# A change to a kernel

A Trainium2 kernel in raw Bass for eight cores. Each change is traced through the code before it is run; then its result is given, and at the end why.

## The inputs

From the reference program:

~~~python
kernel_name = 'mk_seq_postln_d1_jaxref_1024_bf22cf'
def setup_inputs(seed: int = 0):
    np.random.seed(seed)
    _w = jnp.asarray
    def _L0_attn_setup():
        import jax, jax.numpy as jnp
        import numpy as np
        HEADS = 16
        HEAD_DIM = 64
        EMB = 1024
        B, S = (4, 2048)
        SCALE = 1.0 / 8.0
        MASK_PENALTY = -50.0
        key = jax.random.key(seed)
        ks = jax.random.split(key, 5)
        x = jax.random.normal(ks[0], (B, S, EMB), dtype=jnp.float32)
        Wq = jax.random.normal(ks[1], (EMB, HEADS * HEAD_DIM), dtype=jnp.float32) * 0.02
        Wk = jax.random.normal(ks[2], (EMB, HEADS * HEAD_DIM), dtype=jnp.float32) * 0.02
        Wv = jax.random.normal(ks[3], (EMB, HEADS * HEAD_DIM), dtype=jnp.float32) * 0.02
        Wr = jax.random.normal(ks[4], (HEADS * HEAD_DIM, EMB), dtype=jnp.float32) * 0.02
        return {'x': x, 'Wq': Wq, 'Wk': Wk, 'Wv': Wv, 'Wr': Wr}
    _L0_attn_in = _L0_attn_setup()
    def _L0_ffn_setup():
        import jax, jax.numpy as jnp
        import numpy as np
        HIDDEN = 1024
        INNER = 4096
        def _weight_quant(w):
            scale = 1.0 / jnp.clip(jnp.mean(jnp.abs(w)), 1e-05)
            wq = jnp.clip(jnp.round(w * scale), -1.0, 1.0) / scale
            return w + jax.lax.stop_gradient(wq - w)
        def _act_quant(x):
            scale = 127.0 / jnp.clip(jnp.max(jnp.abs(x), axis=-1, keepdims=True), 1e-05)
            xq = jnp.clip(jnp.round(x * scale), -128.0, 127.0) / scale
            return x + jax.lax.stop_gradient(xq - x)
        def _bitlinear(x, w):
            return jnp.einsum('bsi,oi->bso', _act_quant(x), _weight_quant(w))
        key = jax.random.key(seed)
        k0, k1, k2, k3 = jax.random.split(key, 4)
        x = jax.random.normal(k0, (4, 2048, HIDDEN), dtype=jnp.float32)
        w_gate = jax.random.normal(k1, (INNER, HIDDEN), dtype=jnp.float32) / np.sqrt(HIDDEN)
        w_up = jax.random.normal(k2, (INNER, HIDDEN), dtype=jnp.float32) / np.sqrt(HIDDEN)
        w_down = jax.random.normal(k3, (HIDDEN, INNER), dtype=jnp.float32) / np.sqrt(INNER)
        return {'x': x, 'w_gate': w_gate, 'w_up': w_up, 'w_down': w_down}
    _L0_ffn_in = _L0_ffn_setup()
    _d = {
        "L0_attn_x": _L0_attn_in["x"],
        "L0_attn_Wq": _L0_attn_in["Wq"],
        "L0_attn_Wk": _L0_attn_in["Wk"],
        "L0_attn_Wv": _L0_attn_in["Wv"],
        "L0_attn_Wr": _L0_attn_in["Wr"],
        "L0_ffn_w_gate": _L0_ffn_in["w_gate"],
        "L0_ffn_w_up": _L0_ffn_in["w_up"],
        "L0_ffn_w_down": _L0_ffn_in["w_down"],
    }
    _x0 = _d["L0_attn_x"]
    _d["L0_attn_x"] = jax.random.normal(jax.random.fold_in(jax.random.key(seed), 1), (16, 2048, 1024), dtype=_x0.dtype)
    del _x0
    return _d
~~~

## The kernel

This version passes the check below. Parts that the changes do not touch are left out, as marked.

~~~python
from contextlib import ExitStack
import numpy as np
import concourse.bass as bass
import concourse.mybir as mybir
from concourse.bass_utils import run_bass_kernel_spmd
F32 = mybir.dt.float32
BF16 = mybir.dt.bfloat16
FP8 = mybir.dt.float8e4
AF = mybir.ActivationFunctionType
ALU = mybir.AluOpType
AX = mybir.AxisListType.X
MAGIC = float(np.float32(3 * 2.0 ** 22))
C_STAB = 16.0
S, D, H, INNER, SEQS = 2048, 1024, 16, 4096, 2
# ... lines 15 to 21 stand in the diff
def spread(units, first, last):
    out, n = {}, last - first + 1
    halves = [(u, hf) for u in units for hf in (0, 1)]
    for i, h in enumerate(halves):
        out.setdefault(first + i * n // len(halves), []).append(h)
    return out
def plan_projections():
    fill = {0: [((0, "v", 1), 0), ((0, "v", 1), 1)],
            1: [((0, w, 1), hf) for w in "kq" for hf in (0, 1)]}
# ... lines 31 to 33 left out
    for m in range(1, NP):
        fill.update(spread([(m, w, c) for c in range(4) for w in "vkq"], NG * m - 11, NG * m + 8))
# ... lines 36 to 42 left out
DONE_IN = {g: [u for u, hf in hs if hf == 1] for g, hs in FILL.items()}
DONE_IN[-1] = [(0, w, 0) for w in "vkq"]
def plan_weights():
    at = {(0, w): -1 for w in "vkq"}
    at.update({(1, w): 7 + i for i, w in enumerate("vkq")})
    for m in range(2, NP):
        at.update({(m, w): NG * (m - 1) + 5 + 2 * i for i, w in enumerate("vkq")})
    return at
W_AT = plan_weights()
# ... lines 52 to 59 stand in the diff
    PREP += [("abs", _m, i) for i in range(32)] + [("gap", _m, i) for i in range(9)]
    PREP += [("q", _m, i) for i in range(32)] + [("gap", _m, i + 9) for i in range(3)]
# ... lines 62 to 68 left out
WR0 = NG * 15 + 9
WR_AT = {WR0 + 3 * b + jt: (b, jt) for b in range(4) for jt in (0, 1)}
EARLY = 4
class Counts:
# ... lines 73 to 78 left out
    def up(self, name, event, by=1):
        self.value[name] = self.value.get(name, 0) + by
        self.at_event[name, event] = self.value[name]
        return by
    def at(self, name, event):
        return self.known[name, event] if self.known else 1
def build(known):
    nc = bass.Bass("TRN2", target_bir_lowering=False, dynamic_dma_scratch_size=1024)
    C = Counts(nc, known)
    def dram(name, shape, dtype, kind):
        return nc.dram_tensor(name, shape, dtype, kind=kind).ap()
    x_in = dram("x", [SEQS, S, D], F32, "ExternalInput")
    xt_in = dram("xt", [SEQS, D, S], F32, "ExternalInput")
# ... lines 92 to 98 stand in the diff
    otl_sc = dram("otl_sc", [SEQS, 128, PAIRS * S], BF16, "Internal")
    wrh_sc = dram("wrh_sc", [128, DC * D], BF16, "Internal")
    wrl_sc = dram("wrl_sc", [128, DC * D], BF16, "Internal")
    r_sc = dram("r_sc", [4, 4, 512], F32, "Internal")
    ri_sc = dram("ri_sc", [4, 2, 512], F32, "Internal")
    tot_sc = dram("tot_sc", [3, 128], F32, "Internal")
    s_bank = [nc.alloc_psum_tensor(f"sbank{i}", [128, 1024], F32).ap() for i in range(2)]
    bank4 = [nc.alloc_psum_tensor(f"bank{i}", [128, 512], F32).ap() for i in range(4, 8)]
    bank = [s_bank[0][:, 0:512], s_bank[0][:, 512:1024], s_bank[1][:, 0:512], s_bank[1][:, 512:1024]] + bank4
# ... lines 108 to 114 stand in the diff
    epsc = fixed("epsc", [128, 1], F32)
    mcol = fixed("mcol", [128, 3], F32)
    scol = fixed("scol", [128, 3], F32)
    acc = fixed("acc", [128, 32], F32)
    accs = fixed("accs", [128, 1], F32)
    mrow = fixed("mrow", [128, 128], F32)
    rsm = fixed("rsm", [128, 4 * 16], F32)
    rsi = fixed("rsi", [128, 4 * 8], F32)
    bn1 = fixed("bn1", [128, 12], F32)
    bn2 = fixed("bn2", [128, 12], F32)
    st1 = fixed("st1", [128, 16], F32)
    st2 = fixed("st2", [128, 16], F32)
    st3 = fixed("st3", [128, 8], F32)
    cg = fixed("cg", [128, NB], F32)
    cu = fixed("cu", [128, NB], F32)
    cd = fixed("cd", [128, NB], F32)
    pmax = fixed("pmax", [128, OT], F32)
    with ExitStack() as esa:
        def pa(name, shape, dtype, **kw):
            return esa.enter_context(nc.sbuf_tensor(name, shape, dtype, **kw)).ap()
        xh, xl = [], []
# ... lines 136 to 142 stand in the diff
        pw = [pa(f"pw{i}", [128, 1024], F32) for i in range(5)]
        pq = pa("pq", [128, 4 * 1024], FP8)
        qh, ql, kh, kl, vh, vl = {}, {}, {}, {}, {}, {}
        for i in (0, 1):
            qh[i], ql[i] = pa(f"qh{i}", [128, S], BF16), pa(f"ql{i}", [128, S], BF16)
            kh[i], kl[i] = pa(f"kh{i}", [128, S], BF16), pa(f"kl{i}", [128, S], BF16)
            vh[i] = pa(f"vh{i}", [128, 16 * 128], BF16, is_transpose_dest=True)
            vl[i] = pa(f"vl{i}", [128, 16 * 128], BF16, is_transpose_dest=True)
            if i == 0:
                vth = [pa(f"vth{j}", [128, 512], BF16) for j in (0, 1)]
                vtl = [pa(f"vtl{j}", [128, 512], BF16) for j in (0, 1)]
# ... lines 154 to 164 stand in the diff
        wrh = pb("wrh", [128, DC * D], BF16)
        wrl = pb("wrl", [128, DC * D], BF16)
        wg = pb("wg", [128, DC * INNER], FP8)
        wu = pb("wu", [128, DC * INNER], FP8)
        zb = [pb(f"zb{i}", [128, D], F32) for i in range(5)]
        obh = [pb(f"obh{i}", [128, D], BF16) for i in range(2)]
        obl = [pb(f"obl{i}", [128, D], BF16) for i in range(2)]
# ... lines 172 to 181 stand in the diff
    def tile_of(g, i):
        n, gi = divmod(g, NG)
        qt, j = GROUPS[gi]
        return n, qt, 2 * j + i
    def two(ap, a):
# ... lines 187 to 202 stand in the diff
                    C["w0" + w], C.up("w0" + w, 0, 16))
            else:
# ... lines 205 to 208 left out
        def transpose_v(n, c):
            par = c % 2
            e.wait_ge(C["pl"], C.at("pl", (n, "v", c)))
            if n >= 2:
                e.wait_ge(C["av"], C.at("av", NG * (n - 1) - 1))
            for dst, src in ((vh, vth), (vl, vtl)):
                e.dma_start_transpose(
# ... lines 216 to 240 stand in the diff
                for hd in (0, 1):
# ... lines 242 to 249 stand in the diff
                    e.dma_start(out=dst[n // 8, :, cs], in_=src[qt % 2]).then_inc(
                        C[f"so{qt % 2}"], C.up(f"so{qt % 2}", (n, qt), 16))
        def prep(k):
            if prep_step(k + 2, "abs", "q", "r"):
                kind, m, i = PREP[k + 2]
                prev = ring_user(k + 2)
                if prev and prev[0] == "abs":
                    e.wait_ge(C["pa"], C.at("pa", prev))
# ... lines 258 to 275 left out
                    C["ts"], C.up("ts", m, 16))
            if prep_step(k - 4, "abs") and PREP[k - 4][2] == 31:
# ... lines 278 to 284 stand in the diff
                e.dma_start(out=wf_sc[m, :, i * 1024:(i + 1) * 1024], in_=pq[:, i % 4 * 1024:i % 4 * 1024 + 1024]).then_inc(
                    C[f"ps{i % 4}"], C.up(f"ps{i % 4}", (m, i), 16))
# ... lines 287 to 310 left out
        e.dma_start(out=mask, in_=mask_in).then_inc(C["mk0"], C.up("mk0", 0, 16))
        staged = None
        load_w(0, "v", None)
# ... lines 314 to 326 stand in the diff
                    staged = (m, w)
            norm(g)
            if g in PREP_NO:
                prep(PREP_NO[g])
            if g == NG * 15:
# ... lines 332 to 335 left out
            if g == NG * 15 + 2:
                e.wait_ge(C["av"], C.at("av", NG * 15 - 1))
                for p in range(4):
                    e.wait_ge(C[f"ps{p}"], C.at(f"ps{p}", (2, 28 + p)))
# ... lines 340 to 343 left out
            if g == NG * 15 + 9:
# ... lines 345 to 348 left out
                load_res(4)
            if g > WR0 and (g - WR0) % 3 == 0 and (g - WR0) // 3 <= 4:
# ... lines 351 to 356 stand in the diff
        for b in range(NB + 1):
            if b == 0:
                for p in (0, 1):
                    e.wait_ge(C[f"so{p}"], C.at(f"so{p}", (15, 2 + p)))
            for half in (0, 1):
                if b < NB:
# ... lines 363 to 369 left out
                if half == 0 and EARLY <= b + 1 < NB:
                    transpose_x(b + 1)
            if 6 <= b + 3 < NB:
                load_ob(b + 3)
            if 5 <= b + 3 < NB:
# ... lines 375 to 377 left out
        for i in range(5):
            e.wait_ge(C[f"ys{i}"], C.at(f"ys{i}", max(b for b in range(NB) if b % 5 == i)))
    def tensor_prog(e):
        def half_unit(u, hf):
            n, w, c = u
            k = UNIT_NO[u]
            if hf == 0:
                if k >= 2:
# ... lines 386 to 394 stand in the diff
                    i = e.matmul(bank[4 + k % 2], wt[w][:, ws], xt[c][:, xs],
                                 start=dh == 0 and wt is wh and xt is xh, stop=dh == 7 and wt is wl)
            if hf == 1:
                i.then_inc(C["pj"], C.up("pj", u))
        def scores(g):
            n, qt, _ = tile_of(g, 0)
            par = n % 2
            if GROUPS[g % NG][1] == 0:
                e.wait_ge(C["pl"], C.at("pl", (n, "q", qt)))
                e.wait_ge(C["pl"], C.at("pl", (n, "k", qt)))
            for i in (0, 1):
                kc = tile_of(g, i)[2]
                a = qk_cols(qt, kc)
                ks = slice(kc * 128, kc * 128 + 128)
                qs = slice(qt * 512 + a, qt * 512 + 512)
                if g:
                    e.wait_ge(C["ex"], C.at("ex", (g - 1, i)))
                for kt, qv in ((kh, qh), (kh, ql), (kl, qh)):
                    for hd in (0, 1):
                        r = slice(64 * hd, 64 * hd + 64)
                        m = e.matmul(s_bank[i][:, 512 * hd + a:512 * hd + 512], kt[par][r, ks], qv[par][r, qs],
                                     start=kt is kh and qv is qh, stop=kt is kl)
                m.then_inc(C["sc"], C.up("sc", (g, i)))
        def values(g):
            n, qt, kc0 = tile_of(g, 0)
            par = n % 2
# ... lines 421 to 429 stand in the diff
                e.wait_ge(C["lo"], C.at("lo", (g, i)))
# ... lines 431 to 450 stand in the diff
                e.wait_ge(C[f"ob{r}"], C.at(f"ob{r}", b))
            if b == 0:
# ... lines 453 to 456 left out
            for pr in range(DC):
                ps = slice(pr * 128, pr * 128 + 128)
                cs = slice(pr * D + jt * 512, pr * D + jt * 512 + 512)
                for ot, wt in ((obh, wrh), (obh, wrl), (obl, wrh)):
# ... lines 461 to 467 stand in the diff
                e.wait_ge(C["wul"], 16)
            for ot in range(OT):
                bg = 2 * (ot % 2)
                if (b, ot) in ((0, 0), (0, 1)):
                    e.wait_ge(C["ex"], C.at("ex", (G_ALL - 1, ot)))
                elif ot >= 2:
                    e.wait_ge(C["hm"], C.at("hm", (b, ot - 2)))
                else:
                    e.wait_ge(C["hm"], C.at("hm", (b - 1, ot + 6)))
                for dh in range(DC):
                    ws = slice(dh * INNER + ot * 512, dh * INNER + ot * 512 + 512)
                    e.matmul(bank[bg], xqt[b % 4][:, dh * 128:dh * 128 + 128], wg[:, ws], start=dh == 0, stop=dh == 7)
# ... lines 480 to 485 stand in the diff
                e.wait_ge(C["oc"], C.at("oc", (15, 3)))
                e.wait_ge(C["rc"], C.at("rc", (15, 3)))
            else:
                e.wait_ge(C["z2"], C.at("z2", (b - 1, 1)))
            for jt in (0, 1):
                for oc in range(OC):
                    if jt == 0 and oc % 16 == 0:
                        e.wait_ge(C[f"ht{oc // 16}"], C.at(f"ht{oc // 16}", b))
                    i = e.matmul(bank[6 + jt], hqt[b % 2][:, oc * 128:oc * 128 + 128],
                                 wd[:, oc * D + jt * 512:oc * D + jt * 512 + 512], start=oc == 0, stop=oc == OC - 1)
                i.then_inc(C["dn"], C.up("dn", (b, jt)))
        e.wait_ge(C["k0"], C.at("k0", "ones"))
        for w in "vkq":
# ... lines 499 to 504 stand in the diff
                half_unit(u, hf)
# ... lines 506 to 509 left out
        for b in range(NB + 1):
# ... lines 511 to 517 stand in the diff
    def scalar_prog(e):
        def unit_high(u):
# ... lines 520 to 526 left out
            else:
                dst = (kh if w == "k" else qh)[n % 2][:, c * 512:(c + 1) * 512]
# ... lines 529 to 540 stand in the diff
                e.activation(wh[w], pf["vkq".index(w)], AF.Copy).then_inc(C["wh"], C.up("wh", (m, w)))
            else:
                e.wait_ge(C["wld"], C.at("wld", (m, w)))
                e.wait_ge(C["pj"], C.at("pj", (m - 1, w, 3)))
                e.activation(wh[w], wst, AF.Copy).then_inc(C["wh"], C.up("wh", (m, w)))
        def exps(g, i):
            n, qt, kc = tile_of(g, i)
            a, ip = qk_cols(qt, kc), (2 * g + i) % 4
            if kc >= 4 * qt:
                e.wait_ge(C["mk"], C.at("mk", (g, i)))
            else:
# ... lines 552 to 567 stand in the diff
                e.wait_ge(C[f"pw{k % 5}"], C.at(f"pw{k % 5}", (kind, m, i)))
                if m and i == 0:
                    e.wait_ge(C["as"], C.at("as", m - 1))
                e.activation(pw[k % 5], pw[k % 5], AF.Abs, accum_out=acc[:, i:i + 1]).then_inc(
                    C["pa"], C.up("pa", PREP[k]))
            if prep_step(k, "q"):
# ... lines 574 to 577 left out
                e.activation(pw[k % 5], pw[k % 5], AF.Identity, bias=magic, scale=scol[:, m:m + 1]).then_inc(
                    C["pa"], C.up("pa", PREP[k]))
            if prep_step(k, "r"):
                kind, m, i = PREP[k]
                e.wait_ge(C[f"pw{k % 5}"], C.at(f"pw{k % 5}", (kind, m, i)))
                if i == 0:
                    for p in range(4):
                        e.wait_ge(C[f"ps{p}"], C.at(f"ps{p}", (2, 28 + p)))
                else:
                    e.wait_ge(C["rs"], C.at("rs", (i - 1, 1)))
                e.activation(rhl[:, 0:1024], pw[k % 5], AF.Copy).then_inc(C["pa"], C.up("pa", PREP[k]))
# ... lines 589 to 591 left out
        def root2(b):
            e.wait_ge(C["v2"], C.at("v2", b))
# ... lines 594 to 599 stand in the diff
                C["xu"], C.up("xu", b))
# ... lines 601 to 606 left out
                    scale_x(b)
# ... lines 608 to 622 stand in the diff
                prep(PREP_NO[g])
            tail(g)
        e.wait_ge(C["k0"], C.at("k0", "cols"))
        for g in range(-1, G_ALL + 1):
            slot(g)
        for b in range(NB + 1):
            for ot in range(OT if b < NB else 0):
                if b == 0:
                    slot(G_ALL + 1 + ot)
# ... lines 632 to 639 stand in the diff
                root1(b + 1)
            for q in range(4 if b < NB else 0):
# ... lines 642 to 645 left out
                if q == 1 and EARLY <= b + 1 < NB:
# ... lines 647 to 649 left out
    def vector_prog(e):
        def unit_low(u):
            n, w, c = u
            b = bank[4 + UNIT_NO[u] % 2]
            cs = slice(c * 512, (c + 1) * 512)
            hi = vth[c % 2] if w == "v" else (kh if w == "k" else qh)[n % 2][:, cs]
# ... lines 656 to 672 stand in the diff
            a, ip = qk_cols(qt, kc), (2 * g + i) % 4
            e.wait_ge(C["ex"], C.at("ex", (g, i)))
# ... lines 675 to 684 stand in the diff
            if n:
                e.wait_ge(C[f"r3{qt}"], C.at(f"r3{qt}", n - 1))
            v = rsm[:, qt * 16:qt * 16 + 16].rearrange("p (h t c) -> p h t c", h=2, t=2)
            o = rsi[:, qt * 8:qt * 8 + 8].rearrange("p (h c) -> p h c", h=2)
            e.tensor_tensor(o, v[:, :, 0, :], v[:, :, 1, :], ALU.add).then_inc(C["ra"], C.up("ra", (n, qt)))
            e.wait_ge(C["ra"], C.at("ra", (n, qt)))
            e.reciprocal(o, o).then_inc(C["rr"], C.up("rr", (n, qt)))
        def prep(k):
            if prep_step(k - 1, "abs") and PREP[k - 1][2] == 31:
                m = PREP[k - 1][1]
                e.wait_ge(C["pa"], C.at("pa", PREP[k - 1]))
                e.tensor_reduce(accs, acc, AX, ALU.add).then_inc(C["as"], C.up("as", m))
# ... lines 697 to 703 stand in the diff
                    C["m2"], C.up("m2", m))
                e.wait_ge(C["m2"], C.at("m2", m))
                e.reciprocal(sc, mc).then_inc(C["ms"], C.up("ms", m))
            if prep_step(k - 1, "q"):
                kind, m, i = PREP[k - 1]
                e.wait_ge(C["pa"], C.at("pa", PREP[k - 1]))
                u = pw[(k - 1) % 5]
                e.tensor_scalar(u, u, MAGIC + 1.0, MAGIC - 1.0, ALU.min, ALU.max).then_inc(
                    C["pc"], C.up("pc", (m, i)))
            if prep_step(k - 1, "r"):
                kind, m, i = PREP[k - 1]
                e.wait_ge(C["pa"], C.at("pa", PREP[k - 1]))
                e.tensor_tensor(rhl[:, 1024:2048], pw[(k - 1) % 5], rhl[:, 0:1024], ALU.subtract).then_inc(
                    C["pr"], C.up("pr", i))
        def residual1(b):
            z = zb[b % 5]
            e.wait_ge(C[f"zx{b % 5}"], C.at(f"zx{b % 5}", b))
            for jt in (0, 1):
                cs = slice(jt * 512, jt * 512 + 512)
                e.wait_ge(C["wr"], C.at("wr", (b, jt)))
                e.tensor_tensor(z[:, cs], bank[4 + jt], z[:, cs], ALU.add).then_inc(C["z"], C.up("z", (b, jt)))
# ... lines 725 to 734 left out
        def norm1(b):
# ... lines 736 to 739 left out
            e.scalar_tensor_tensor(st1[:, 4:5], st1[:, 0:1], -1.0, st1[:, 3:4], ALU.mult, ALU.mult).then_inc(
                C["n1"], C.up("n1", (b, 1)))
            e.wait_ge(C["n1"], C.at("n1", (b, 1)))
            e.tensor_scalar(z, z, st1[:, 3:4], st1[:, 4:5], ALU.mult, ALU.add).then_inc(C["n1"], C.up("n1", (b, 2)))
# ... lines 744 to 750 left out
            for m, col in ((0, cg), (1, cu)):
                e.scalar_tensor_tensor(col[:, b:b + 1], st1[:, 6:7], 1.0 / 127.0, mcol[:, m:m + 1],
                                       ALU.mult, ALU.mult).then_inc(C["cgu"], C.up("cgu", (b, m)))
# ... lines 754 to 756 left out
            e.tensor_scalar(st1[:, 8:9], st1[:, 7:8], 127.0, None, ALU.mult).then_inc(C["sx"], C.up("sx", b))
        def quant_x(b):
# ... lines 759 to 761 left out
            e.tensor_scalar(xq, xu, -MAGIC, None, ALU.add).then_inc(C["xq"], C.up("xq", b))
        def residual2(b):
            z = zb[b % 5]
            for jt in (0, 1):
                cs = slice(jt * 512, jt * 512 + 512)
                e.wait_ge(C["dn"], C.at("dn", (b, jt)))
                e.scalar_tensor_tensor(z[:, cs], bank[6 + jt], cd[:, b:b + 1], z[:, cs], ALU.mult, ALU.add).then_inc(
# ... lines 769 to 775 left out
        def norm2(b):
# ... lines 777 to 780 left out
            e.scalar_tensor_tensor(st2[:, 4:5], st2[:, 0:1], -1.0, st2[:, 3:4], ALU.mult, ALU.mult).then_inc(
                C["n2"], C.up("n2", (b, 1)))
            e.wait_ge(C["n2"], C.at("n2", (b, 1)))
            e.tensor_scalar(z, z, st2[:, 3:4], st2[:, 4:5], ALU.mult, ALU.add).then_inc(C["y2"], C.up("y2", b))
        def scale_h(b):
# ... lines 786 to 794 left out
            e.tensor_scalar(st3[:, 3:4], st3[:, 2:3], 127.0, None, ALU.mult).then_inc(C["sh"], C.up("sh", b))
            e.scalar_tensor_tensor(st3[:, 4:5], st3[:, 1:2], 1.0 / 127.0, cu[:, b:b + 1], ALU.mult, ALU.mult).then_inc(
                C["n3"], C.up("n3", (b, 3)))
            e.wait_ge(C["n3"], C.at("n3", (b, 3)))
            e.tensor_tensor(cd[:, b:b + 1], st3[:, 4:5], mcol[:, 2:3], ALU.mult).then_inc(C["cd"], C.up("cd", b))
        def quant_h(b, q):
            cs = slice(q * 1024, (q + 1) * 1024)
# ... lines 802 to 807 stand in the diff
            for b in range(EARLY):
# ... lines 809 to 815 left out
        def slot(g):
            for u in DONE_IN.get(g - 1, ()):
                unit_low(u)
            if g - 2 in ENDS:
                out_copy(*ENDS[g - 2])
            if 0 <= g < G_ALL:
                masked(g, 0)
# ... lines 823 to 832 stand in the diff
        e.memset(negC, -C_STAB).then_inc(C["k0"], C.up("k0", "negC"))
        e.memset(magic, MAGIC).then_inc(C["k0"], C.up("k0", "magic"))
        e.memset(epsc, 1e-5).then_inc(C["k0"], C.up("k0", "cols"))
        e.memset(ones_bf, 1.0).then_inc(C["k0"], C.up("k0", "ones"))
        e.wait_ge(C["mk0"], 16)
        for g in range(-1, G_ALL + 1):
            slot(g)
        for b in range(NB + 1):
            for ot in range(OT if b < NB else 0):
                if b == 0:
                    slot(G_ALL + 1 + ot)
                hs = h[:, ot * 512:(ot + 1) * 512]
# ... lines 845 to 850 stand in the diff
                e.tensor_reduce(pmax[:, ot:ot + 1], hs, AX, ALU.max, apply_absolute_value=True).then_inc(
                    C["pm"], C.up("pm", (b, ot)))
            early = EARLY <= b + 1 < NB
# ... lines 854 to 856 left out
            if b < NB:
# ... lines 858 to 860 left out
            if b < NB:
# ... lines 862 to 865 left out
            if b < NB:
# ... lines 867 to 871 left out
    def pool_prog(e):
        def w_low(m, w):
# ... lines 874 to 876 left out
            e.tensor_tensor(wl[w], pf["vkq".index(w)] if m == 0 else wst, wh[w], ALU.subtract).then_inc(
                C["wl"], C.up("wl", (m, w)))
        def out_norm(n, qt):
# ... lines 880 to 894 stand in the diff
                e.wait_ge(C["pc"], C.at("pc", (m, i)))
                if m or i >= 4:
                    e.wait_ge(C[f"ps{i % 4}"], C.at(f"ps{i % 4}", (m, i - 4) if i >= 4 else (m - 1, 28 + i)))
                e.tensor_tensor(pq[:, i % 4 * 1024:i % 4 * 1024 + 1024], pw[(k - 2) % 5],
# ... lines 899 to 910 stand in the diff
        blk.scalar(scalar_prog)
# ... lines 912 to 914 left out
def kernel(L0_attn_x, L0_attn_Wq, L0_attn_Wk, L0_attn_Wv, L0_attn_Wr,
# ... lines 916 to 918 left out
    x = np.ascontiguousarray(np.asarray(L0_attn_x, np.float32))
    wp = np.stack([np.asarray(w, np.float32).reshape(DC, 128, PAIRS, 128).transpose(2, 1, 0, 3).reshape(PAIRS, 128, D)
                   for w in (L0_attn_Wq, L0_attn_Wk, L0_attn_Wv)])
    wr = np.asarray(L0_attn_Wr, np.float32).reshape(DC, 128, D).transpose(1, 0, 2).reshape(128, DC * D)
    wf = np.stack([np.asarray(w, np.float32).T.reshape(n, 128, -1).transpose(1, 0, 2).reshape(128, 32 * 1024)
                   for w, n in ((L0_ffn_w_gate, DC), (L0_ffn_w_up, DC), (L0_ffn_w_down, OC))])
# ... lines 925 to 931 stand in the diff
        m["x"] = np.ascontiguousarray(x[2 * core: 2 * core + 2])
        m["xt"] = np.ascontiguousarray(x[2 * core: 2 * core + 2].transpose(0, 2, 1))
        in_maps.append(m)
    res = run_bass_kernel_spmd(nc, in_maps, core_ids=list(range(8)))
    out = np.concatenate([np.asarray(r["y"], np.float32) for r in res.results], axis=0)
    return out.reshape(16, 2048, 1024)
~~~

## The check

Each version is built for the chip and then run in the instruction-level simulator with its race detector on. The run must end, and the outputs must be finite and agree with the reference within bounds. A version can fail by a data race, a semaphore race, a deadlock, NaN or inf, wrong values, a read of memory that it has not written, or a refusal by the build. The simulator fills memory that was never written with NaN and refuses most reads of bytes that still belong to an earlier tile.

## Change 1, to the kernel above

~~~diff
--- before.py
+++ after.py
@@ -15,7 +15,7 @@
 PAIRS, NP, NG = 8, 16, 20
 DC, OC, OT, NB = 8, 32, 8, 32
 G_ALL = NP * NG
-TAIL = 12
+TAIL = 15
 GROUPS = [(qt, j) for qt in range(4) for j in range(2 * qt + 2)]
 LAST_OF = {qt: max(i for i, (t, _) in enumerate(GROUPS) if t == qt) for qt in range(4)}
 ENDS = {n * NG + LAST_OF[qt]: (n, qt) for n in range(NP) for qt in range(4)}
@@ -52,8 +52,8 @@
 W_IN = {}
 for _u, _g in sorted(W_AT.items(), key=lambda t: t[1]):
     W_IN.setdefault(_g, []).append(_u)
-X_IN = {-1: [(0, 0, 0), (0, 0, 1)], 0: [(0, 1, 0), (0, 1, 1)], 1: [(0, 2, 0), (0, 2, 1)], 3: [(0, 3, 0), (0, 3, 1)]}
-X_IN.update({NG * 7 - 4 + 5 * c + hf: [(1, c, hf)] for c in range(4) for hf in (0, 1)})
+X_IN = {g: [(0, c, p) for p in range(4)] for g, c in ((-1, 0), (0, 1), (1, 2), (3, 3))}
+X_IN.update({NG * 7 - 5 + 5 * c + p: [(1, c, p)] for c in range(4) for p in range(4)})
 PREP_SLOTS = list(range(NG, NG * 15))
 PREP = [("gap", 0, 20), ("gap", 0, 21)]
 for _m in range(3):
@@ -92,7 +92,7 @@
     wp_in = dram("wp", [3, PAIRS, 128, D], F32, "ExternalInput")
     wr_in = dram("wr", [128, DC * D], F32, "ExternalInput")
     wf_in = dram("wf", [3, 128, 32 * 1024], F32, "ExternalInput")
-    mask_in = dram("mask", [128, 256], F32, "ExternalInput")
+    mask_in = dram("mask", [128, 128], F32, "ExternalInput")
     y_out = dram("y", [SEQS * S, D], F32, "ExternalOutput")
     wf_sc = dram("wf_sc", [3, 128, 32 * 1024], FP8, "Internal")
     oth_sc = dram("oth_sc", [SEQS, 128, PAIRS * S], BF16, "Internal")
@@ -108,7 +108,7 @@
     o_bank, r_bank = bank[6], bank[7]
     def fixed(name, shape, dtype):
         return nc.alloc_sbuf_tensor(name, shape, dtype).ap()
-    mask = fixed("mask_sb", [128, 256], F32)
+    mask = fixed("mask_sb", [128, 128], F32)
     ones_bf = fixed("ones_bf", [128, 32], BF16)
     negC = fixed("negC", [128, 1], F32)
     magic = fixed("magic", [128, 1], F32)
@@ -136,7 +136,7 @@
         for c in range(4):
             xh.append(pa(f"xh{c}", [128, DC * 512], BF16))
             xl.append(pa(f"xl{c}", [128, DC * 512], BF16))
-        xst = [pa(f"xst{i}", [128, 4 * 512], F32) for i in (0, 1)]
+        xst = [pa(f"xst{i}", [128, 2 * 512], F32) for i in (0, 1)]
         wh = {w: pa("wh" + w, [128, D], BF16) for w in "vkq"}
         wl = {w: pa("wl" + w, [128, D], BF16) for w in "vkq"}
         wst = pa("wst", [128, D], F32)
@@ -154,11 +154,14 @@
         pf = [pa(f"pf{i}", [128, 1024], F32) for i in range(4)]
         plo = [pa(f"plo{i}", [128, 1024], BF16) for i in range(4)]
         ocp = [pa(f"ocp{i}", [128, 512], F32) for i in range(4)]
-        rcp = [pa(f"rcp{i}", [128, 512], F32) for i in range(2)]
+        rcp = pa("rcp", [128, 512], F32)
         rb = [pa(f"rb{i}", [128, 512], F32) for i in range(2)]
         onh = [pa(f"onh{i}", [128, 512], BF16) for i in range(2)]
         onl = [pa(f"onl{i}", [128, 512], BF16) for i in range(2)]
-        onf = pa("onf", [128, 512], F32)
+        acc_v = pa("acc_v", [128, 1024], F32)
+        acc_g = pa("acc_g", [128, 1024], F32)
+        tot = pa("tot", [128, 1024], F32)
+        totl = pa("totl", [128, 1024], BF16)
     with ExitStack() as esb:
         def pb(name, shape, dtype, **kw):
             return esb.enter_context(nc.sbuf_tensor(name, shape, dtype, **kw)).ap()
@@ -172,10 +175,10 @@
         xqt = [pb(f"xqt{i}", [128, D], BF16, is_transpose_dest=True) for i in range(4)]
         xq = pb("xq", [128, D], BF16)
         xu = pb("xu", [128, D], F32)
+        sg = [pb(f"sg{i}", [128, 512], F32) for i in range(2)]
         wd = pb("wd", [128, OC * D], FP8)
         h = pb("h", [128, INNER], F32)
         hq = pb("hq", [128, INNER], BF16)
-        sg = [pb(f"sg{i}", [128, 512], F32) for i in range(2)]
         hqt = [pb(f"hqt{i}", [128, INNER], BF16, is_transpose_dest=True) for i in range(2)]
     def qk_cols(qt, kc):
         return max(0, 128 * (kc - 4 * qt))
@@ -187,16 +190,18 @@
         return ap.rearrange("p (h c) -> p h c", h=2)[:, :, a:512]
     def high_view(i, hd, a):
         return pf[i].bitcast(BF16).rearrange("p (h c two) -> p h c two", h=2, two=2)[:, hd, a:512, 1]
+    def tot_high(hd):
+        return tot.bitcast(BF16).rearrange("p (h c two) -> p h c two", h=2, two=2)[:, hd, :, 1]
     rhl = pq.bitcast(BF16)
     def sync_prog(e):
-        def load_x(s, c, hf):
-            if (s, c) != (0, 0):
-                ps, pc = (s, c - 1) if c else (0, 3)
-                e.wait_ge(C["xl"], C.at("xl", (ps, pc, hf)))
-            e.dma_start(out=xst[hf].rearrange("p (dh t) -> p dh t", dh=4),
-                        in_=xt_in[s].rearrange("(dh p) t -> p dh t", p=128)[:, 4 * hf:4 * hf + 4,
+        def load_x(s, c, p):
+            if (s, c, p) > (0, 0, 1):
+                before = (s, c, p - 2) if p >= 2 else (s, c - 1, p + 2) if c else (0, 3, p + 2)
+                e.wait_ge(C["xl"], C.at("xl", before))
+            e.dma_start(out=xst[p % 2].rearrange("p (dh t) -> p dh t", dh=2),
+                        in_=xt_in[s].rearrange("(dh p) t -> p dh t", p=128)[:, 2 * p:2 * p + 2,
                                                                            c * 512:(c + 1) * 512]
-                        ).then_inc(C[f"xld{hf}"], C.up(f"xld{hf}", (s, c), 16))
+                        ).then_inc(C[f"xld{p % 2}"], C.up(f"xld{p % 2}", (s, c, p), 16))
         def load_w(m, w, prev):
             if m == 0:
                 e.dma_start(out=pf["vkq".index(w)], in_=wp_in["qkv".index(w), 0]).then_inc(
@@ -216,25 +221,25 @@
                     dst[n % 2][:, c * 512:(c + 1) * 512].rearrange("p (blk t) -> p blk t", blk=4),
                     src[par]).then_inc(C[f"vt{par}"], C.up(f"vt{par}", (n, c), 16))
         def norm(g):
-            if g - 3 in ENDS:
-                n, qt = ENDS[g - 3]
+            if g - 6 in ENDS:
+                n, qt = ENDS[g - 6]
                 e.wait_ge(C["rc"], C.at("rc", (n, qt)))
-                e.dma_start(out=r_sc[qt], in_=rcp[qt % 2][0:128:32, :]).then_inc(
+                e.dma_start(out=r_sc[qt], in_=rcp[0:128:32, :]).then_inc(
                     C[f"r1{qt}"], C.up(f"r1{qt}", n, 16))
-            if g - 4 in ENDS:
-                n, qt = ENDS[g - 4]
+            if g - 7 in ENDS:
+                n, qt = ENDS[g - 7]
                 e.wait_ge(C[f"r1{qt}"], C.at(f"r1{qt}", n))
                 e.dma_start(out=rsm[:, qt * 16:qt * 16 + 16].rearrange("p (s c) -> p s c", s=4),
                             in_=r_sc[qt].rearrange("s (p c) -> p s c", c=4)).then_inc(
                     C[f"r2{qt}"], C.up(f"r2{qt}", n, 16))
-            if g - 6 in ENDS:
-                n, qt = ENDS[g - 6]
+            if g - 9 in ENDS:
+                n, qt = ENDS[g - 9]
                 e.wait_ge(C["rr"], C.at("rr", (n, qt)))
                 e.dma_start(out=ri_sc[qt].rearrange("h (p c) -> p h c", c=4),
                             in_=rsi[:, qt * 8:qt * 8 + 8].rearrange("p (h c) -> p h c", h=2)).then_inc(
                     C[f"r3{qt}"], C.up(f"r3{qt}", n, 16))
-            if g - 7 in ENDS:
-                n, qt = ENDS[g - 7]
+            if g - 10 in ENDS:
+                n, qt = ENDS[g - 10]
                 e.wait_ge(C[f"r3{qt}"], C.at(f"r3{qt}", n))
                 if n or qt >= 2:
                     e.wait_ge(C["on"], C.at("on", (n, qt - 2) if qt >= 2 else (n - 1, qt + 2)))
@@ -242,8 +247,8 @@
                     e.dma_start(out=rb[qt % 2][64 * hd:64 * hd + 64, :],
                                 in_=ri_sc[qt, hd:hd + 1, :].broadcast_to([64, 512])).then_inc(
                         C[f"r4{qt % 2}"], C.up(f"r4{qt % 2}", (n, qt), 16))
-            if g - 11 in ENDS:
-                n, qt = ENDS[g - 11]
+            if g - 14 in ENDS:
+                n, qt = ENDS[g - 14]
                 e.wait_ge(C["ol"], C.at("ol", (n, qt)))
                 cs = slice((n % 8) * S + qt * 512, (n % 8) * S + qt * 512 + 512)
                 for dst, src in ((oth_sc, onh), (otl_sc, onl)):
@@ -278,7 +283,7 @@
                 m = PREP[k - 4][1]
                 e.wait_ge(C["ts"], C.at("ts", m))
                 e.dma_start(out=mrow, in_=tot_sc[m:m + 1, :].broadcast_to([128, 128])).then_inc(
-                    C["tl"], C.up("tl", m, 16))
+                    C["ml"], C.up("ml", m, 16))
             if prep_step(k - 3, "q"):
                 kind, m, i = PREP[k - 3]
                 e.wait_ge(C["pp"], C.at("pp", (m, i)))
@@ -314,13 +319,15 @@
         load_x(0, 0, 0)
         load_x(0, 0, 1)
         load_w(0, "k", None)
+        load_x(0, 0, 2)
+        load_x(0, 0, 3)
         load_w(0, "q", None)
         for g in range(-1, G_ALL + TAIL):
             for u in DONE_IN.get(g - 1, ()):
                 if u[1] == "v":
                     transpose_v(u[0], u[2])
-            for s, c, hf in X_IN.get(g + 1, ()) if g + 1 > -1 else ():
-                load_x(s, c, hf)
+            for s, c, p in X_IN.get(g + 1, ()):
+                load_x(s, c, p)
             if g + 1 in W_IN and g >= 0:
                 for m, w in W_IN[g + 1]:
                     load_w(m, w, staged)
@@ -351,6 +358,7 @@
                 load_ob((g - WR0) // 3 + 1)
             if g == G_ALL:
                 e.wait_ge(C["av"], C.at("av", G_ALL - 1))
+                e.wait_ge(C["tt"], C.at("tt", (15, 3)))
                 e.dma_start(out=wd, in_=wf_sc[2]).then_inc(C["wdl"], C.up("wdl", 0, 16))
             if (g - WR0 - 7) % 3 == 0 and 0 <= (g - WR0 - 7) // 3 < 4:
                 transpose_x((g - WR0 - 7) // 3)
@@ -386,9 +394,9 @@
                     e.wait_ge(C["pl"], k - 1)
                 if c == 0:
                     e.wait_ge(C["wl"], C.at("wl", (n, w)))
-            if n % 8 == 0:
-                e.wait_ge(C["xl"], C.at("xl", (n // 8, c, hf)))
             for dh in range(4 * hf, 4 * hf + 4):
+                if n % 8 == 0 and dh % 2 == 0:
+                    e.wait_ge(C["xl"], C.at("xl", (n // 8, c, dh // 2)))
                 ws = slice(dh * 128, dh * 128 + 128)
                 xs = slice(dh * 512, dh * 512 + 512)
                 for wt, xt in ((wh, xh), (wh, xl), (wl, xh)):
@@ -421,9 +429,7 @@
             if kc0 == 0:
                 e.wait_ge(C[f"vt{qt % 2}"], C.at(f"vt{qt % 2}", (n, qt)))
                 if g > 1:
-                    pn, pt = ENDS[g - 1]
-                    e.wait_ge(C["oc"], C.at("oc", (pn, pt)))
-                    e.wait_ge(C["rc"], C.at("rc", (pn, pt)))
+                    e.wait_ge(C["oc"], C.at("oc", ENDS[g - 1]))
             for i in (0, 1):
                 kc = kc0 + i
                 a, ip = qk_cols(qt, kc), (2 * g + i) % 4
@@ -431,20 +437,21 @@
                 first, last = kc == 0, kc == 4 * qt + 3
                 for vt, hi in ((vh, True), (vl, True), (vh, False)):
                     for hd in (0, 1):
-                        e.matmul(o_bank[64 * hd:64 * hd + 64, a:512],
+                        m = e.matmul(o_bank[64 * hd:64 * hd + 64, a:512],
                                  vt[par][:, kc * 128 + 64 * hd:kc * 128 + 64 * hd + 64],
                                  high_view(ip, hd, a) if hi else plo[ip][:, 512 * hd + a:512 * hd + 512],
                                  start=first and vt is vh and hi, stop=last and not hi)
-            for i in (0, 1):
-                kc = kc0 + i
-                a, ip = qk_cols(qt, kc), (2 * g + i) % 4
-                first, last = kc == 0, kc == 4 * qt + 3
-                for hd in (0, 1):
-                    e.matmul(r_bank[64 * hd:64 * hd + 32, a:512], ones_bf, high_view(ip, hd, a),
-                             start=first, stop=last)
-                    m = e.matmul(r_bank[64 * hd + 32:64 * hd + 64, a:512], ones_bf,
-                                 plo[ip][:, 512 * hd + a:512 * hd + 512], start=first, stop=last)
             m.then_inc(C["av"], C.up("av", g))
+        def row_sums(n, qt):
+            e.wait_ge(C["tl"], C.at("tl", (n, qt)))
+            if n or qt:
+                pn, pt = (n, qt - 1) if qt else (n - 1, 3)
+                e.wait_ge(C["rc"], C.at("rc", (pn, pt)))
+            for hd in (0, 1):
+                e.matmul(r_bank[64 * hd:64 * hd + 32, :], ones_bf, tot_high(hd), start=True, stop=True)
+                m = e.matmul(r_bank[64 * hd + 32:64 * hd + 64, :], ones_bf, totl[:, 512 * hd:512 * hd + 512],
+                             start=True, stop=True)
+            m.then_inc(C["rw"], C.up("rw", (n, qt)))
         def out_proj(b, jt):
             r = b % 2
             if jt == 0:
@@ -461,7 +468,7 @@
                     i = e.matmul(bank[4 + jt], ot[r][:, ps], wt[:, cs], start=pr == 0 and wt is wrh and ot is obh,
                                  stop=pr == DC - 1 and ot is obl)
             i.then_inc(C["wr"], C.up("wr", (b, jt)))
-        def gate_up(b):
+        def gate_up(b, last_rows=False):
             e.wait_ge(C["xt"], C.at("xt", b))
             if b == 0:
                 e.wait_ge(C["wgl"], 16)
@@ -480,6 +487,8 @@
                     i = e.matmul(bank[bg + 1], xqt[b % 4][:, dh * 128:dh * 128 + 128], wu[:, ws],
                                  start=dh == 0, stop=dh == 7)
                 i.then_inc(C["gu"], C.up("gu", (b, ot)))
+                if last_rows and ot == 2:
+                    row_sums(15, 3)
         def down(b):
             if b == 0:
                 e.wait_ge(C["wdl"], 16)
@@ -499,6 +508,8 @@
             for hf in (0, 1):
                 half_unit((0, w, 0), hf)
         for g in range(G_ALL + 1):
+            if g - 4 in ENDS:
+                row_sums(*ENDS[g - 4])
             if g < G_ALL:
                 scores(g)
             for u, hf in FILL.get(g, ()):
@@ -511,7 +522,9 @@
             if EARLY <= b + 1 < NB:
                 out_proj(b + 1, 0)
                 out_proj(b + 1, 1)
-            if b < NB:
+            if b == 0:
+                gate_up(0, True)
+            elif b < NB:
                 gate_up(b)
             if b:
                 down(b - 1)
@@ -529,12 +542,12 @@
                 if n >= 2:
                     e.wait_ge(C["sc"], C.at("sc", (NG * (n - 1) - 1, 1)))
             e.activation(dst, b, AF.Copy).then_inc(C["ph"], C.up("ph", u))
-        def x_high(s, c, hf):
-            e.wait_ge(C[f"xld{hf}"], C.at(f"xld{hf}", (s, c)))
+        def x_high(s, c, p):
+            e.wait_ge(C[f"xld{p % 2}"], C.at(f"xld{p % 2}", (s, c, p)))
             if s:
                 e.wait_ge(C["pj"], C.at("pj", (7, "q", c)))
-            e.activation(xh[c][:, 2048 * hf:2048 * hf + 2048], xst[hf], AF.Copy).then_inc(
-                C["xh"], C.up("xh", (s, c, hf)))
+            e.activation(xh[c][:, 1024 * p:1024 * p + 1024], xst[p % 2], AF.Copy).then_inc(
+                C["xh"], C.up("xh", (s, c, p)))
         def w_high(m, w):
             if m == 0:
                 e.wait_ge(C["w0" + w], 16)
@@ -552,16 +565,20 @@
                 e.wait_ge(C["sc"], C.at("sc", (g, i)))
             if g >= 2:
                 e.wait_ge(C["av"], C.at("av", g - 2))
+                if i == 0:
+                    e.wait_ge(C["sv"], C.at("sv", g - 2))
+                else:
+                    e.wait_ge(C["sp"], C.at("sp", g - 2))
             elif (g, i) in ((0, 0), (0, 1), (1, 0)):
                 e.wait_ge(C["wl"], C.at("wl", (0, "q")))
             e.activation(two(pf[ip], a), two(s_bank[i], a), AF.Exp, bias=negC, scale=0.125).then_inc(
                 C["ex"], C.up("ex", (g, i)))
         def row_copy(n, qt):
-            e.wait_ge(C["av"], C.at("av", NG * n + LAST_OF[qt]))
-            if n or qt >= 2:
-                pn, pt = (n, qt - 2) if qt >= 2 else (n - 1, qt + 2)
+            e.wait_ge(C["rw"], C.at("rw", (n, qt)))
+            if n or qt:
+                pn, pt = (n, qt - 1) if qt else (n - 1, 3)
                 e.wait_ge(C[f"r1{pt}"], C.at(f"r1{pt}", pn))
-            e.activation(rcp[qt % 2], r_bank, AF.Copy).then_inc(C["rc"], C.up("rc", (n, qt)))
+            e.activation(rcp, r_bank, AF.Copy).then_inc(C["rc"], C.up("rc", (n, qt)))
         def prep(k):
             if prep_step(k, "abs"):
                 kind, m, i = PREP[k]
@@ -594,6 +611,9 @@
             e.activation(st2[:, 2:3], st2[:, 1:2], AF.Sqrt, bias=epsc).then_inc(C["sd2"], C.up("sd2", b))
         def scale_x(b):
             e.wait_ge(C["sx"], C.at("sx", b))
+            if b == 0:
+                e.wait_ge(C["vt0"], C.at("vt0", (15, 2)))
+                e.wait_ge(C["vt1"], C.at("vt1", (15, 3)))
             if b:
                 e.wait_ge(C["xq"], C.at("xq", b - 1))
             e.activation(xu, zb[b % 5], AF.Identity, bias=magic, scale=st1[:, 8:9]).then_inc(
@@ -608,15 +628,15 @@
         def slot(g):
             for u in DONE_IN.get(g - 1, ()):
                 unit_high(u)
-            if g - 2 in ENDS:
-                row_copy(*ENDS[g - 2])
+            if g - 5 in ENDS:
+                row_copy(*ENDS[g - 5])
             if 0 <= g < G_ALL:
                 exps(g, 0)
                 exps(g, 1)
             if g == -1:
                 w_high(0, "v")
-            for s, c, hf in X_IN.get(g, ()):
-                x_high(s, c, hf)
+            for s, c, p in X_IN.get(g, ()):
+                x_high(s, c, p)
             for m, w in W_IN.get(g, ())[g == -1:]:
                 w_high(m, w)
             if g in PREP_NO:
@@ -632,8 +652,6 @@
                 e.wait_ge(C["gu"], C.at("gu", (b, ot)))
                 if b or ot >= 2:
                     e.wait_ge(C["hm"], C.at("hm", (b, ot - 2) if ot >= 2 else (b - 1, ot + 6)))
-                elif ot == 0:
-                    e.wait_ge(C["on"], C.at("on", (15, 1)))
                 e.activation(sg[ot % 2], bank[2 * (ot % 2)], AF.Silu, scale=cg[:, b:b + 1]).then_inc(
                     C["sg"], C.up("sg", (b, ot)))
             if EARLY <= b + 1 < NB:
@@ -656,17 +674,18 @@
             lo = vtl[c % 2] if w == "v" else (kl if w == "k" else ql)[n % 2][:, cs]
             e.wait_ge(C["ph"], C.at("ph", u))
             e.tensor_tensor(lo, b, hi, ALU.subtract).then_inc(C["pl"], C.up("pl", u))
-        def x_low(s, c, hf):
-            e.wait_ge(C["xh"], C.at("xh", (s, c, hf)))
-            e.tensor_tensor(xl[c][:, 2048 * hf:2048 * hf + 2048], xst[hf], xh[c][:, 2048 * hf:2048 * hf + 2048],
-                            ALU.subtract).then_inc(C["xl"], C.up("xl", (s, c, hf)))
+        def x_low(s, c, p):
+            xs = slice(1024 * p, 1024 * p + 1024)
+            e.wait_ge(C["xh"], C.at("xh", (s, c, p)))
+            e.tensor_tensor(xl[c][:, xs], xst[p % 2], xh[c][:, xs], ALU.subtract).then_inc(
+                C["xl"], C.up("xl", (s, c, p)))
         def masked(g, i):
             n, qt, kc = tile_of(g, i)
             if kc >= 4 * qt:
                 a = qk_cols(qt, kc)
                 v = s_bank[i].rearrange("p (h c) -> p h c", h=2)[:, :, a:a + 128]
                 e.wait_ge(C["sc"], C.at("sc", (g, i)))
-                e.tensor_tensor(v, v, mask.rearrange("p (h c) -> p h c", h=2), ALU.add).then_inc(
+                e.tensor_tensor(v, v, mask.unsqueeze(1).broadcast_to([128, 2, 128]), ALU.add).then_inc(
                     C["mk"], C.up("mk", (g, i)))
         def low(g, i):
             n, qt, kc = tile_of(g, i)
@@ -675,10 +694,28 @@
             hv = pf[ip].bitcast(BF16).rearrange("p (h c two) -> p h c two", h=2, two=2)[:, :, a:512, 1]
             e.tensor_tensor(two(plo[ip], a), two(pf[ip], a), hv, ALU.subtract).then_inc(
                 C["lo"], C.up("lo", (g, i)))
+        def sum_tile(g):
+            n, qt, kc = tile_of(g, 0)
+            a, ip = qk_cols(qt, kc), 2 * g % 4
+            if kc == 0:
+                if g:
+                    e.wait_ge(C["tt"], C.at("tt", ENDS[g - 1]))
+                e.tensor_copy(acc_v, pf[ip]).then_inc(C["sv"], C.up("sv", g))
+            else:
+                e.wait_ge(C["sv"], C.at("sv", g - 1))
+                e.tensor_tensor(two(acc_v, a), two(acc_v, a), two(pf[ip], a), ALU.add).then_inc(
+                    C["sv"], C.up("sv", g))
+        def tot_low(n, qt):
+            hv = tot.bitcast(BF16).rearrange("p (h c two) -> p h c two", h=2, two=2)[:, :, :, 1]
+            e.wait_ge(C["tt"], C.at("tt", (n, qt)))
+            if n or qt:
+                pn, pt = (n, qt - 1) if qt else (n - 1, 3)
+                e.wait_ge(C["rw"], C.at("rw", (pn, pt)))
+            e.tensor_tensor(two(totl, 0), two(tot, 0), hv, ALU.subtract).then_inc(C["tl"], C.up("tl", (n, qt)))
         def out_copy(n, qt):
             e.wait_ge(C["av"], C.at("av", NG * n + LAST_OF[qt]))
             if n:
-                e.wait_ge(C["on"], C.at("on", (n - 1, qt)))
+                e.wait_ge(C["ol"], C.at("ol", (n - 1, qt)))
             e.tensor_copy(ocp[qt], o_bank).then_inc(C["oc"], C.up("oc", (n, qt)))
         def row_inv(n, qt):
             e.wait_ge(C[f"r2{qt}"], C.at(f"r2{qt}", n))
@@ -697,7 +734,7 @@
             if prep_step(k - 6, "abs") and PREP[k - 6][2] == 31:
                 m = PREP[k - 6][1]
                 mc, sc = mcol[:, m:m + 1], scol[:, m:m + 1]
-                e.wait_ge(C["tl"], C.at("tl", m))
+                e.wait_ge(C["ml"], C.at("ml", m))
                 e.tensor_reduce(mc, mrow, AX, ALU.add).then_inc(C["m1"], C.up("m1", m))
                 e.wait_ge(C["m1"], C.at("m1", m))
                 e.tensor_scalar(mc, mc, 1.0 / (D * INNER), 1e-5, ALU.mult, ALU.max).then_inc(
@@ -802,6 +839,8 @@
             e.wait_ge(C["hu"], C.at("hu", (b, q)))
             if b and q % 2 == 0:
                 e.wait_ge(C[f"ht{q // 2}"], C.at(f"ht{q // 2}", b - 1))
+            if (b, q) == (0, 0):
+                e.wait_ge(C["ol"], C.at("ol", (15, 3)))
             e.tensor_scalar(hq[:, cs], h[:, cs], -MAGIC, None, ALU.add).then_inc(C["hq"], C.up("hq", (b, q)))
         def tail(g):
             t = g - (WR0 + 1)
@@ -823,10 +862,13 @@
                 masked(g, 1)
                 low(g, 0)
                 low(g, 1)
-            if g - 5 in ENDS:
-                row_inv(*ENDS[g - 5])
-            for s, c, hf in X_IN.get(g, ()):
-                x_low(s, c, hf)
+                sum_tile(g)
+            if g - 3 in ENDS:
+                tot_low(*ENDS[g - 3])
+            if g - 8 in ENDS:
+                row_inv(*ENDS[g - 8])
+            for s, c, p in X_IN.get(g, ()):
+                x_low(s, c, p)
             if g in PREP_NO:
                 prep(PREP_NO[g])
             tail(g)
@@ -845,6 +887,9 @@
                 e.wait_ge(C["sg"], C.at("sg", (b, ot)))
                 if b and ot == 0:
                     e.wait_ge(C["hq"], C.at("hq", (b - 1, 3)))
+                elif ot == 0:
+                    e.wait_ge(C["sp"], C.at("sp", G_ALL - 1))
+                    e.wait_ge(C["ol"], C.at("ol", (15, 0)))
                 e.tensor_tensor(hs, bank[2 * (ot % 2) + 1], sg[ot % 2], ALU.mult).then_inc(
                     C["hm"], C.up("hm", (b, ot)))
                 e.wait_ge(C["hm"], C.at("hm", (b, ot)))
@@ -880,15 +925,39 @@
             par = qt % 2
             e.wait_ge(C[f"r4{par}"], C.at(f"r4{par}", (n, qt)))
             e.wait_ge(C["oc"], C.at("oc", (n, qt)))
-            if (n, qt) != (0, 0):
-                e.wait_ge(C["ol"], C.at("ol", (n, qt - 1) if qt else (n - 1, 3)))
-            e.tensor_tensor(onf, ocp[qt], rb[par], ALU.mult).then_inc(C["on"], C.up("on", (n, qt)))
+            o = ocp[qt]
+            e.tensor_tensor(o, o, rb[par], ALU.mult).then_inc(C["on"], C.up("on", (n, qt)))
             e.wait_ge(C["on"], C.at("on", (n, qt)))
             if n or qt >= 2:
                 e.wait_ge(C[f"so{par}"], C.at(f"so{par}", (n, qt - 2) if qt >= 2 else (n - 1, qt + 2)))
-            e.tensor_copy(onh[par], onf).then_inc(C["oh"], C.up("oh", (n, qt)))
+            e.tensor_copy(onh[par], o).then_inc(C["oh"], C.up("oh", (n, qt)))
             e.wait_ge(C["oh"], C.at("oh", (n, qt)))
-            e.tensor_tensor(onl[par], onf, onh[par], ALU.subtract).then_inc(C["ol"], C.up("ol", (n, qt)))
+            e.tensor_tensor(onl[par], o, onh[par], ALU.subtract).then_inc(C["ol"], C.up("ol", (n, qt)))
+        def sum_tile(g):
+            n, qt, kc = tile_of(g, 1)
+            a, ip = qk_cols(qt, kc), (2 * g + 1) % 4
+            e.wait_ge(C["ex"], C.at("ex", (g, 1)))
+            if kc == 1:
+                if g:
+                    e.wait_ge(C["tt"], C.at("tt", ENDS[g - 1]))
+                if a:
+                    e.memset(acc_g.rearrange("p (h c) -> p h c", h=2)[:, :, 0:a], 0.0).then_inc(
+                        C["sz"], C.up("sz", g))
+                e.tensor_copy(two(acc_g, a), two(pf[ip], a)).then_inc(C["sp"], C.up("sp", g))
+            else:
+                e.wait_ge(C["sp"], C.at("sp", g - 1))
+                if kc == 3 and qt == 0:
+                    e.wait_ge(C["sz"], C.at("sz", g - 1))
+                e.tensor_tensor(two(acc_g, a), two(acc_g, a), two(pf[ip], a), ALU.add).then_inc(
+                    C["sp"], C.up("sp", g))
+        def sum_all(n, qt):
+            g = NG * n + LAST_OF[qt]
+            e.wait_ge(C["sp"], C.at("sp", g))
+            e.wait_ge(C["sv"], C.at("sv", g))
+            if n or qt:
+                pn, pt = (n, qt - 1) if qt else (n - 1, 3)
+                e.wait_ge(C["rw"], C.at("rw", (pn, pt)))
+            e.tensor_tensor(tot, acc_v, acc_g, ALU.add).then_inc(C["tt"], C.up("tt", (n, qt)))
         def prep(k):
             if prep_step(k - 2, "q"):
                 kind, m, i = PREP[k - 2]
@@ -899,12 +968,16 @@
                                 magic.broadcast_to([128, 1024]), ALU.subtract, saturate=False).then_inc(
                     C["pp"], C.up("pp", (m, i)))
         for g in range(-1, G_ALL + TAIL):
+            if 0 <= g < G_ALL:
+                sum_tile(g)
+            if g in ENDS:
+                sum_all(*ENDS[g])
             for m, w in W_IN.get(g, ()):
                 w_low(m, w)
             if g in PREP_NO:
                 prep(PREP_NO[g])
-            if g - 9 in ENDS:
-                out_norm(*ENDS[g - 9])
+            if g - 12 in ENDS:
+                out_norm(*ENDS[g - 12])
     with nc.Block() as blk:
         blk.sync(sync_prog)
         blk.tensor(tensor_prog)
@@ -925,7 +998,7 @@
     p, j = np.arange(128)[:, None], np.arange(128)[None, :]
     mask = np.where(p > j, np.float32(-400.0), np.float32(0.0)).astype(np.float32)
     base = dict(wp=np.ascontiguousarray(wp), wr=np.ascontiguousarray(wr), wf=np.ascontiguousarray(wf),
-                mask=np.ascontiguousarray(np.concatenate([mask, mask], axis=1)))
+                mask=mask)
     in_maps = []
     for core in range(8):
         m = dict(base)
~~~

### Trace

1. The hunks, in order.
- `TAIL` 12→15. `X_IN` holds quarter pieces p=0..3 instead of halves.
- `mask` is [128,128], broadcast over the two heads in `masked`.
- `xst` halves in size. `rcp` is single, `onf` goes, and `acc_v`, `acc_g`, `tot`, `totl` come. `sg` moves ahead of `wd`.
- `load_x`, `x_high`, `x_low`: piece index p, semaphores `xld0/1`, `xh`, `xl`.
- `norm`: delays 3,4,6,7,11 become 6,7,9,10,14. The mrow load uses `ml`, freeing `tl`.
- `wd` load: extra wait on `tt`.
- `values`: row-sum matmuls removed. `row_sums` is new (semaphore `rw`, PSUM `r_bank`), called at `g - 4 in ENDS` and in `gate_up(0, True)`.
- Scalar: `exps` waits `sv`/`sp`; `row_copy` waits `rw` and moves to g-5; `scale_x` gains `vt` waits.
- Vector: `sum_tile` (acc_v, `sv`), `tot_low` (totl, `tl`), `row_inv` at g-8, new waits before `h` and `hq`.
- Pool: `sum_tile` (acc_g, `sp`, `sz`), `sum_all` (tot, `tt`), `out_norm` in place in `ocp`, at g-12.

2. Space. Added: 3×4096 + 2048 = 14336. Removed: onf 2048, one rcp 2048, xst 8192, mask 512. Net +1536, so the first scope needs a sum in bytes.
- xh and xl 65536, xst 8192, wh and wl 12288, wst 4096, pw 20480, pq 4096, q/k/v 49152, vth and vtl 4096.
- pf 16384, plo 8192, ocp 8192, rcp 2048, rb 4096, onh and onl 4096, the new four 14336.
- That is 225280. Fixed tensors come to about 2312 and the scratch to 1024, giving 228616 against 229376. It fits by some hundreds of bytes, which small alignment padding does not use up.

3. X pieces at the start. `load_x(0,0,0)` and `(0,0,1)` take no wait. `(0,0,2)` waits `xl` of `(0,0,0)`, which Vector raises in slot -1 after Scalar's `x_high(0,0,0)`. Does sync block anything Scalar needs first? Scalar's slot -1 does `w_high(0,"v")`, then the pieces; `w0v` was loaded before them. `load_w(0,"q")` follows `(0,0,3)`, which needs only `xl(0,0,1)`.
At sync g=-1, `(0,1,2)` waits `xl(0,1,0)`, which Vector raises in slot 0 after `ex(0)`. That needs the first v, k and q units, whose weights are already loaded, and the mask, which sync loads first. No cycle here.
For s=1 the keys 135+5c+p are distinct for p<4.

4. The row-sum ring, with numbers. The GROUPS counts 2,4,6,8 give LAST_OF 1, 5, 11, 19. So ENDS holds 1→(0,0), 5→(0,1), 11→(0,2), 19→(0,3), 21→(1,0), 25→(1,1).
- Vector, `sum_tile(g)` at kc==0: `e.wait_ge(C["tt"], C.at("tt", ENDS[g - 1]))`.
- Pool, `sum_all(n, qt)` in its own iteration g: `e.wait_ge(C["rw"], C.at("rw", (pn, pt)))`, then increments `tt`.
- Tensor, `row_sums` in iteration end+4: `e.wait_ge(C["tl"], C.at("tl", (n, qt)))`, then increments `rw`.
- Vector, `tot_low` in slot end+3: increments `tl`.
The question is whether an end's `tt` can be demanded before the preceding end's `tl` has been issued on the same Vector queue.

5. The first trips.
- g=2 (qt=1 starts): Vector waits `tt`(0,0)=1. `sum_all(0,0)` has no `rw` wait, as n and qt are 0. Passes.
- g=6: waits `tt`(0,1)=2, and `sum_all(0,1)` waits `rw`(0,0). `row_sums(0,0)` is at Tensor iteration 5 and needs `tl`(0,0) from Vector slot 4, earlier than slot 6. Tensor reaches iteration 5 after `values(3)`. Passes.
- g=12: waits `tt`(0,2)=3, needing `rw`(0,1) from Tensor 9 and `tl`(0,1) from Vector slot 8. Passes.
- g=20: waits `tt`(0,3)=4, needing `rw`(0,2) from Tensor 15 and `tl`(0,2) from Vector slot 14. Passes.

6. The first short gap, g=22. `tile_of(22, 0)`: divmod gives (1, 2) and GROUPS[2] is (1, 0), so kc is 0. Vector's `sum_tile(22)` waits `tt` for ENDS[21] = (1,0), count 5.
Only Pool's `sum_all(1,0)`, in iteration 21, raises the fifth `tt`. There n=1 and qt=0, so (pn, pt) = (0,3) and Pool waits `rw` ≥ 4.
The fourth `rw` comes from `row_sums(0,3)` at Tensor iteration 23, which waits `tl` ≥ 4.
The fourth `tl` comes from `tot_low(0,3)`, at Vector slot g with g-3 = 19, hence slot 22. Its place within that slot decides:
`+                sum_tile(g)`
`+            if g - 3 in ENDS:`
`+                tot_low(*ENDS[g - 3])`
The `sum_tile` stands first. Vector therefore sits on the `tt` wait with the `tl` producer behind it in its own stream.

7. Can anything break the ring? A second `tl` source might: the mrow load formerly used `tl` but now uses `ml`, and no printed line but `tot_low` increments `tl`. `rw` is raised only in `row_sums`, and `tt` only in `sum_all`. With counts rising by one per event in program order, `tt`≥5, `rw`≥4 and `tl`≥4 are exact; none can be met by an earlier event. Pool has one program, so it cannot skip ahead to another `tt`. The overview in the Trainium skill says that each engine has its own instruction stream and that engines synchronise only through semaphores, so another engine cannot release Vector's pending wait out of turn.
The cycle is Vector `sum_tile(22)` → Pool `sum_all(1,0)` → Tensor `row_sums(0,3)` → Vector `tot_low(0,3)`, behind `sum_tile(22)`. It recurs for every n from 1 and depends on no timing.

8. Is slot 22 reached? `row_sums(0,2)` at Tensor 15 waits `rc`(0,1), from Scalar slot 10. `row_copy(0,2)` in Scalar slot 16 waits `r1` of (0,1), sent by sync at g=11. `exps(g)` wants `sv`/`sp` of g-2, both already issued. Nothing printed stops progress before slot 22.

9. Remaining places, briefly.
- `acc_g` for qt=0: `memset` of columns 0..127 raises `sz`, the copy covers 128..511, and g+1 waits both `sz` and `sp`. For qt≥1, a=0 and the copy is full.
- `acc_v` at kc=0 has a=0, so the copy is full. Each tile is therefore written before it is read.
- `r_bank`: four 32-partition blocks, all 512 columns, each start=True. Every partition that `row_copy` reads is written. A second group waits `rc`.
- `tot` is rewritten only after `rw`, which follows `tl`, so both readers have finished.
- `out_norm` in place: `out_copy` now waits `ol` of the preceding n, covering the last read of `ocp`.
- Pool's new operands are all in SBUF, which the GPSIMD page's rule of no PSUM access permits.
- `high_view` remains the matmul's moving operand in `values`, and `pf` reuse is held by `av`, `sv` and `sp`.

10. Weighing. The data hazards examined close and space is tight but sufficient. One fault stands: the four-way wait cycle at g=22, certain on every schedule. No race was found that precedes it. The forecast is that the run stops with Vector, Pool and Tensor waiting on each other at the start of the second head pair's second query tile.

Verdict before the run: it deadlocks (chance of passing: 3 in 100).

### Result

The version deadlocked.

~~~text
DeadlockException: Deadlock detected!
simulate(): machine quiescent with 5 timeline(s) still parked — deadlock:
  Core 0: PL waits for PE, PE waits for DVE, DVE waits for PL.
  Core 0: PL is stuck at I-37447 (EventSemaphore, just before kernel.py:960): s_rw (Sem182) is 3 and must be >= 4. PE I-3662 (Matmult, kernel.py:452) would add 1, but comes 5 instructions after I-3657, where PE is stuck; 60 more instructions would add to it.
  Core 0: PE is stuck at I-3657 (EventSemaphore, just before kernel.py:451): s_tl (Sem181) is 3 and must be >= 4. DVE I-30511 (TensorTensor, kernel.py:714) would add 1, but comes 4 instructions after I-30507, where DVE is stuck; 60 more instructions would add to it.
  Core 0: DVE is stuck at I-30507 (EventSemaphore, just before kernel.py:703): s_tt (Sem163) is 4 and must be >= 5. PL I-37448 (TensorTensor, kernel.py:960) would add 1, but comes 1 instruction after I-37447, where PL is stuck; 59 more instructions would add to it.
  Core 0: ACT is stuck at I-25414 (EventSemaphore, just before kernel.py:574): s_sc (Sem177) is 46 and must be >= 47. PE I-3669 (Matmult, kernel.py:423) would add 1, but comes 12 instructions after I-3657, where PE is stuck; 593 more instructions would add to it.
  Core 0: SP is stuck at I-147 (EventSemaphore, just before kernel.py:220): s_pl (Sem107) is 20 and must be >= 22. DVE I-30522 (TensorTensor, kernel.py:676) would add 1, but comes 15 instructions after I-30507, where DVE is stuck; 171 more instructions would add to it.
~~~

## Trying a fix

Steps 6 and 7 found this ring: `s_tt` 4 of 5 is Vector's `sum_tile(22)`, `s_rw` 3 of 4 is Pool's `sum_all(1,0)`, and `s_tl` 3 of 4 is Tensor's `row_sums(0,3)`. The repair has to issue `tot_low` before `sum_tile` in Vector's slot.

~~~diff
--- before.py
+++ after.py
@@ -863,7 +863,8 @@
                 low(g, 0)
                 low(g, 1)
-                sum_tile(g)
             if g - 3 in ENDS:
                 tot_low(*ENDS[g - 3])
+            if 0 <= g < G_ALL:
+                sum_tile(g)
             if g - 8 in ENDS:
                 row_inv(*ENDS[g - 8])
~~~

At slot 22 `tot_low(0,3)` needs only `tt` 4 and `rw` 3, both already reached. `row_sums(0,3)` then opens `sum_all(1,0)` and `sum_tile(22)`. Tensor reaches iteration 23 without anything later from Vector or Pool. The same holds in every later round. The last end is unchanged, at slot 322. No count or space changes. What remains is a hidden race in the moved buffers of the second scope, whose load waits are partly left out. Chance of passing: 83 in 100.

The patched version passed the check.

The run confirms that the order of `tot_low` and `sum_tile` in Vector's slot was the fault, and that no second one stood behind it under this check; the patched version was not run on a chip. The patch cures the ring, adds no wait and gives up no part of the change. By the printed code, `tot_low` could also stand above `masked(g, 0)`.

## Why change 1 failed

A wait must not stand on an engine ahead of the increment that it needs through other engines. The rule comes from the code and the overview page: each engine runs its own stream and only semaphores join them. Before the change the row sums were matmuls inside `values`, released by `av`, so no such ring ran through Vector and Pool. A chip would hang too, since unsatisfiable semaphore waits hang a kernel; not run.

The trace in hindsight. Steps 6 and 7 decided it, and both hold: `sum_tile(22)` stood above `tot_low(0,3)` in the same slot.

Step 5's "after `values(3)`" rests on left-out lines, since the `values` call is not printed. Step 2's total takes the scratch as 1024 bytes per partition from `dynamic_dma_scratch_size=1024`. The first run settles that the build found space and that slot 22 is reached, as step 8 said. It stopped there; step 9's closures in later slots were exercised by the run of the patched version, which passed.

To carry over. When a change adds a ring of waits through several engines, compare its lag in slots with the shortest distance between two successive ends, and check that within a slot the producer stands above the wait that needs it on the same queue.
